# A change to a kernel

A Trainium2 kernel in raw Bass. Each change is traced through the code before it is run; then its result is given, and at the end why.

## The inputs

From the reference program:

~~~python
kernel_name = 'mk_seq_preln_d1_jaxref_r8_e7e0e7'
~~~

The reference program's inputs, by name, type and shape:

~~~text
L0_attn_x: float32 [8, 512, 128]
L0_attn_Wq: float32 [128, 1024]
L0_attn_bq: float32 [1024]
L0_attn_Wkv: float32 [128, 2048]
L0_attn_bkv: float32 [2048]
L0_attn_Wo: float32 [1024, 128]
L0_attn_bo: float32 [128]
L0_ffn_w1s: float32 [128, 512]
L0_ffn_w2s: float32 [128, 512]
L0_ffn_w3s: float32 [512, 128]
L0_ffn_W1: float32 [8, 128, 512]
L0_ffn_W2: float32 [8, 128, 512]
L0_ffn_W3: float32 [8, 512, 128]
L0_ffn_Wg: float32 [128, 8]
~~~

## The kernel

This version passes the check below. Parts that the changes do not touch are left out, as marked.

~~~python
from contextlib import ExitStack
import concourse.bass as bass
from concourse import mybir
F32 = mybir.dt.float32
F32R = mybir.dt.float32r
BF16 = mybir.dt.bfloat16
F16 = mybir.dt.float16
U32 = mybir.dt.uint32
I32 = mybir.dt.int32
ALU = mybir.AluOpType
ACT = mybir.ActivationFunctionType
AX_X = mybir.AxisListType.X
P = 128
BATCH, SEQ, EMB = 8, 512, 128
HEADS, DHEAD = 16, 64
HALF = DHEAD // 2
GROUP = P // HALF
GROUPS = HEADS // GROUP
QT = SEQ // P
UNITS = [[(0, 0), (1, 0), (1, 1)], [(2, k) for k in range(3)], [(3, k) for k in range(4)]]
NU = len(UNITS)
STEPS = GROUP * NU
BSTEPS = GROUPS * STEPS
GW = GROUP * DHEAD
TILES = BATCH * QT
EPS = 1e-5
EXPERTS, INTER = 8, 512
TOKENS = BATCH * SEQ
ROW = EMB + 1
NOBODY = TOKENS
RTILES = TILES + EXPERTS - 1
SLOTS = RTILES * P
CHUNK = INTER // P
RING = 8
AHEAD = 2
NEG = -1e30
# ... lines 37 to 49 stand in the diff
CHUNKS_PER_BATCH = sum(len(chunks_of(i)) for i in range(GROUPS))
assert CHUNKS_PER_BATCH % 2 == 0
def chunk_at(b, hg, kind, last=False):
    n = chunks_before(hg, kind, last)
    return FIRST_CHUNKS + CHUNKS_PER_BATCH * b + n, (FIRST_CHUNKS + n) % 2
def first_chunk(m):
    return m, m % 2
def end_chunk(i):
    m, bank = chunk_at(BATCH - 1, GROUPS - 1, WO, True)
    return m + 1 + i, (bank + 1 + i) % 2
def attention(nc, ctx, x, wqk, wv, wo, bqk, bv, bo, tables, x_res, xn2, logits, xt2_all, zeros_to, consts):
    def sb(name, shape, dt):
        return ctx.enter_context(nc.sbuf_tensor(name, shape, dt))
# ... lines 63 to 69 stand in the diff
    wv_lo = sb("wv_lo", [P, NG, GW], F16)
    wo_hi = sb("wo_hi", [P, 2 * NG, EMB], F16)
    wo_lo = sb("wo_lo", [P, 2 * NG, EMB], F16)
    wo_raw = xn2[:, :, :].rearrange("p t r -> p (t r)")[:, 0:2 * NG * EMB].rearrange("p (g m) -> p g m", m=EMB)
    rope = sb("rope", [P, 2, 2, 2, SEQ], F32)
    bqk_s = sb("bqk_s", [P, NG, 4], F32)
    bv_s = sb("bv_s", [P, 2 * NG], F32)
    bo_s = sb("bo_s", [P, 1], F32)
    ident = consts["ident"]
    ident_b = sb("ident_b", [P, P], BF16)
    causal = sb("causal", [P, P], BF16)
    zero_row = sb("zero_row", [P, ROW], F32)
    bias_col = sb("bias_col", [P, 1], F32)
    acc = sb("acc", [P, SEQ], F32)
    stats = sb("stats", [P, QT, 6], F32)
    mv = sb("mv", [P, QT, 2], F32)
    veps = sb("veps", [P, QT], F32)
    mhalf = sb("mhalf", [P, QT], F32)
    wait_pad = sb("wait_pad", [P, 1], F32)
    rstd = sb("rstd", [P, QT], F32)
    xn = sb("xn", [P, QT, EMB], F32)
    stats2 = sb("stats2", [P, QT, 6], F32)
    mv2 = sb("mv2", [P, QT, 2], F32)
    veps2 = sb("veps2", [P, QT], F32)
    rstd2 = sb("rstd2", [P, QT], F32)
    xn2_t = sb("xn2_t", [P, QT, EMB], F32)
    xt2 = sb("xt2", [P, SEQ], F32)
    wg_s = sb("wg_s", [P, EXPERTS], F32)
    xt_hi = sb("xt_hi", [P, 2, SEQ], F16)
    xt_lo = sb("xt_lo", [P, 2, SEQ], F16)
    k_half = sb("k_half", [P, 2, SEQ], F32)
# ... lines 101 to 109 stand in the diff
    up = sb("up", [P, 2], I32)
    down = sb("down", [P, 2], I32)
    rope_down = sb("rope_down", [P, 1], F32)
    o_up = sb("o_up", [P, 1], F32)
    o_down = sb("o_down", [P, 1], F32)
    w_up, wo_up = (up[:, i:i + 1].bitcast(F32) for i in range(2))
    w_down, wo_down = (down[:, i:i + 1].bitcast(F32) for i in range(2))
    w_pieces = ((wqk_hi, wqk_lo, 0, 1), (wv_hi, wv_lo, 0, 1), (wqk_hi, wqk_lo, 1, 2), (wqk_hi, wqk_lo, 2, NG), (wv_hi, wv_lo, 1, NG))
    def w_piece(k):
        hi, lo, g0, g1 = w_pieces[k]
        first, wide = (0, 4 * P) if hi is wqk_hi else (NG * 4 * P, GW)
        flat = (lambda t: t[:, g0:g1, :, :].rearrange("p g k m -> p (g k m)")) if hi is wqk_hi else (
            lambda t: t[:, g0:g1, :].rearrange("p g m -> p (g m)"))
        return flat(hi), flat(lo), w_raw[:, first + g0 * wide:first + g1 * wide]
    probs = [sb(f"probs{u}", [P, len(UNITS[u]) * P], F32) for u in range(NU)]
    pt_hi = [sb(f"pt_hi{u}", [P, len(UNITS[u]), P], F16) for u in range(NU)]
    pt_lo = [sb(f"pt_lo{u}", [P, len(UNITS[u]), P], F16) for u in range(NU)]
    negmax = sb("negmax", [P, 2, QT, GROUP], F32)
    rowsum = sb("rowsum", [P, 2, QT, GROUP], F32)
    recip = sb("recip", [P, QT, GROUP], F32)
    o_sb = sb("o_sb", [P, QT, GW], F32)
    ot_hi = sb("ot_hi", [P, 2, QT, P], F16)
    ot_lo = sb("ot_lo", [P, 2, QT, P], F16)
    with ExitStack() as pctx:
        ps_s = pctx.enter_context(nc.psum_tensor("ps_s", [P, 2, 512], F32))
        ps_pt = pctx.enter_context(nc.psum_tensor("ps_pt", [P, 2, 512], F32))
        ps_o = pctx.enter_context(nc.psum_tensor("ps_o", [P, 2, 2, GW], F32))
        ps_m = pctx.enter_context(nc.psum_tensor("ps_m", [P, 2, 512], F32))
        in_qkv = sem("in_qkv")
        in_rope = sem("in_rope")
        in_w = sem("in_w")
        in_next = sem("in_next")
# ... lines 142 to 146 left out
        wsplit = sem("wsplit")
# ... lines 148 to 151 left out
        chunk = sem("chunk")
# ... lines 153 to 162 left out
        qmul = sem("qmul")
        qad = sem("qad")
        qam = sem("qam")
        radd = sem("radd")
        rhi = sem("rhi")
        rlo = sem("rlo")
        stacked = [sem(f"stacked{h}") for h in range(GROUP)]
        wsum = sem("wsum")
# ... lines 171 to 190 left out
        otd = sem("otd")
# ... lines 192 to 195 left out
        resd = sem("resd")
        block = pctx.enter_context(nc.Block())
        def tiles_of(u):
            blocks = UNITS[u]
            return [(i, slice(P * min(n for n, b in enumerate(blocks) if b[0] == i),
                              P * (1 + max(n for n, b in enumerate(blocks) if b[0] == i))))
                    for i in sorted({b[0] for b in blocks})]
        def place(j):
            return j % NU, (j % STEPS) // NU, (j // STEPS) % 2
        @block.sync
        def _(sp):
            xr = x.rearrange("b (t p) e -> p (b t) e", p=P)
            sp.dma_start(x_res[:, QT:2 * QT, :], xr[:, 0:QT, :]).then_inc(in_x0, 16)
            sp.dma_start(w_raw[:, 0:4 * NG * P], wqk).then_inc(in_qkv, 16)
            sp.dma_start(w_raw[:, 4 * NG * P:4 * NG * P + NG * GW], wv).then_inc(in_qkv, 16)
            sp.dma_start(ident[:, :], tables["ident"]).then_inc(in_qkv, 16)
            sp.dma_start(bqk_s[:, :, :], bqk).then_inc(in_qkv, 16)
            sp.dma_start(rope[:, :, :, :, :], tables["rope"]).then_inc(in_rope, 16)
            for dst, src in ((wo_raw.rearrange("p g m -> p (g m)"), wo), (bv_s[:, :], bv),
                             (bo_s[:, :], bo.rearrange("(e o) -> e o", o=1)), (ident_b[:, :], tables["ident_b"]),
                             (causal[:, :], tables["causal"]), (wg_s[:, :], tables["wg"])):
                sp.dma_start(dst, src).then_inc(in_w, 16)
            next_consts = [name for name in consts if name != "ident"]
            for name in next_consts:
                sp.dma_start(consts[name][:, :], tables[name]).then_inc(in_next, 16)
            sp.dma_start(x_res[:, 2 * QT:, :], xr[:, QT:, :]).then_inc(in_x, 16)
            def stack_head(G, h):
                used = STEPS * (G - 1) + NU * (h + 1)
                if not isinstance(G, int):
                    used = sp.snap(used)
                if h == 0:
                    sp.wait_ge(rlo, 2 * G + 2)
# ... lines 228 to 234 stand in the diff
                    back = bass.AP(tensor=src.tensor, offset=src.offset + 3 * SEQ,
                                   ap=[list(src.ap[0]), [-SEQ, 3], [1, SEQ]])
                    sp.dma_start(low, back).then_inc(stacked[h], 16)
            def save_xn2(b):
                dst = xn2[:, bass.ds(b * QT, QT), 0:EMB] if isinstance(b, int) else xn2_slot(b)
                x_off = b * (P * SEQ) if isinstance(b, int) else sp.snap(b * (P * SEQ))
                sp.wait_ge(ln2, 13 * b + 13)
                sp.dma_start(dst, xn2_t[:, :, :]).then_inc(xn2_saved, 16)
                x_dst = bass.AP(tensor=xt2_all.tensor, offset=x_off, ap=[[SEQ, P], [1, SEQ]])
                sp.wait_ge(xt2d, b + 1)
                sp.dma_start(x_dst, xt2[:, :]).then_inc(xt2_saved, 16)
            def xn2_slot(b):
                full = xn2[:, 0:QT, 0:EMB]
                return bass.AP(tensor=full.tensor, offset=sp.snap(b * (QT * ROW)), ap=[list(a) for a in full.ap])
            def batch(b, last):
                for hg in range(NG - 1 if last else NG):
                    for h in range(GROUP):
                        stack_head(NG * b + hg + 1, h)
                    if hg == 1:
                        save_xn2(b)
            sp.sem_inc(xn2_saved, 16)
            sp.sem_inc(xt2_saved, 16)
            for h in range(GROUP):
                stack_head(0, h)
            sp.wait_ge(const, 7)
            sp.dma_start(zeros_to, zero_row[:, :].rearrange("p (o r) -> p o r", o=1).broadcast_to([P, SLOTS // P, ROW])).then_inc(filled, 16)
            for b in range(BATCH):
                batch(b, b == BATCH - 1)
            save_xn2(BATCH)
            for sm, v in ((xn2_saved, 16 * (BATCH + 2)), (xt2_saved, 16 * (BATCH + 2)), (filled, 16),
                          (in_next, 16 * len(next_consts))):
                sp.wait_ge(sm, v)
        @block.gpsimd
        def _(pool):
# ... lines 269 to 286 left out
                    nc.gpsimd.tensor_scalar(veps2[:, :], mv2[:, :, 1], EPS, 1.0, ALU.add, ALU.mult).then_inc(ln2, 1)
                pool.wait_ge(ln2, 13 * b + 9)
                nc.gpsimd.tensor_tensor(rstd2[:, :], veps2[:, :], mhalf[:, :], ALU.pow).then_inc(ln2_rstd, 1)
            def normalised(out, slot, mv, rstd, ln, ln_rstd, n):
                pool.wait_ge(ln_rstd, n + 1)
                xs = x_res[:, bass.ds(slot * QT, QT), :]
                by_row = lambda a: a.unsqueeze(2).broadcast_to([P, QT, EMB])
                nc.gpsimd.tensor_tensor(out[:, :, :], xs, by_row(mv[:, :, 0]), ALU.subtract).then_inc(ln, 2)
                pool.wait_ge(ln, 13 * n + 11)
                nc.gpsimd.tensor_tensor(out[:, :, :], out[:, :, :], by_row(rstd[:, :]), ALU.mult).then_inc(ln, 2)
            def norm_rows(n):
                rstd_of(n)
                pool.wait_ge(xt_h, n)
                normalised(xn, n + 1, mv, rstd, ln, ln_rstd, n)
            def norm2_rows(b):
                rstd2_of(b)
                pool.wait_ge(xn2_saved, 16 * b + 16)
                pool.wait_ge(xt2_saved, 16 * b + 16)
                normalised(xn2_t, b, mv2, rstd2, ln2, ln2_rstd, b)
            def k_products(G):
                for ab in range(2):
                    pool.wait_ge(kbd, 2 * G + ab + 1)
                    nc.gpsimd.tensor_tensor(prod[:, 0, ab, :, :], k_half[:, ab:ab + 1, :].broadcast_to([P, 2, SEQ]),
                                            rope[:, 0, ab, :, :], ALU.mult).then_inc(kmul, 1)
            def q_first(G):
                pool.wait_ge(qad, G - 1)
                pool.wait_ge(radd, 2 * G)
                nc.gpsimd.tensor_tensor(prod[:, 1, 0, :, :], qa_half[:, :].unsqueeze(1).broadcast_to([P, 2, SEQ]),
                                        rope[:, 1, 0, :, :], ALU.mult).then_inc(qam, 1)
            def rotate(G, kq):
                if kq:
                    pool.wait_ge(qam, G)
                pool.wait_ge(qmul if kq else kmul, G + 3 if kq else 2 * G + 2)
# ... lines 320 to 345 stand in the diff
                    norm2_rows(norm2)
# ... lines 347 to 354 stand in the diff
                        group_work(NG * b + hg + 1, b + 1 if hg == 0 and not last else None,
                                   b if hg == 1 else None, not (last and hg == NG - 2))
            rstd_of(0)
            pool.wait_ge(roped, 2)
            k_products(0)
            k_products(1)
            rotate(1, 0)
            for b in range(BATCH):
                batch(b, b == BATCH - 1)
            rstd2_of(BATCH)
        @block.scalar
        def _(act):
# ... lines 367 to 373 stand in the diff
            def xt_high(b, at):
                m, bank = at
                act.wait_ge(chunk, m + 1)
                nc.scalar.copy(xt_hi[:, b % 2, :], ps_m[:, bank, :]).then_inc(xt_h, 1)
            def xt2_copy(b, at):
                m, bank = at
                act.wait_ge(chunk, m + 1)
                act.wait_ge(xt2_saved, 16 * b + 16)
# ... lines 382 to 388 stand in the diff
                if not first:
                    act.wait_ge(kmul, 2 * (G - 1) + ab + 1)
                nc.scalar.activation(k_half[:, ab, :], ps_m[:, bank, :], ACT.Identity, bias=bqk_s[:, hg, ab:ab + 1]).then_inc(kbd, 1)
            def q_bias(G, hg, at):
                m, bank = at
                act.wait_ge(chunk, m + 1)
                act.wait_ge(qam, G - 1)
                nc.scalar.activation(qa_half[:, :], ps_m[:, bank, :], ACT.Identity, bias=bqk_s[:, hg, QA:QA + 1]).then_inc(qad, 1)
            def v_first(G, c, par, at, first):
                m, bank = at
                act.wait_ge(chunk, m + 1)
                if not first:
                    act.wait_ge(pvd, STEPS * (G - 1) + 3)
                nc.scalar.activation(v_parts[:, par, 0, 2 * c:2 * c + 2, :].rearrange("p t d -> p (t d)"), ps_m[:, bank, :],
                                     ACT.Copy, scale=V_DOWN).then_inc(v1, 1)
            def exp(n, j):
                u, h, par = place(j)
                act.wait_ge(maxed, n + 1)
                act.wait_ge(turned, n + 1)
                for i, cols in tiles_of(u):
                    last = nc.scalar.activation(probs[u][:, cols], ps_s[:, j % 2, cols], ACT.Exp, bias=negmax[:, par, i, h:h + 1],
                                                accum_out=rowsum[:, par, i, h:h + 1])
                last.then_inc(expd, 1)
            def pt_high(n, j):
                u = j % NU
                act.wait_ge(turned, n + 4)
                act.wait_ge(pvd, n + 1)
                nc.scalar.copy(pt_hi[u][:, :, :].rearrange("p k q -> p (k q)"),
                               ps_pt[:, j % 2, 0:len(UNITS[u]) * P]).then_inc(pthi, 1)
            def ot_copy(c, at):
                m, bank = at
                act.wait_ge(chunk, m + 1)
                nc.scalar.copy(ot_hi[:, :, 2 * c:2 * c + 2, :].rearrange("p f t q -> p f (t q)"),
                               ps_m[:, bank, :].rearrange("p (f q) -> p f q", f=2)).then_inc(otd, 1)
            def batch(b, last):
                for hg in range(NG):
                    tail = last and hg == NG - 1
                    G = NG * b + hg + 1
                    for t in range(STEPS):
                        j = STEPS * hg + t
                        if not (last and j + 2 >= BSTEPS):
                            exp(BSTEPS * b + j + 2, j + 2)
                        if not (last and j + 1 >= BSTEPS):
                            pt_high(BSTEPS * b + j + 1, j + 1)
                        for c in range(2):
                            if t == SLOT_OF[(OT0, OT1)[c]]:
                                ot_copy(c, chunk_at(b, hg, OT0 + c, last))
                        if not tail:
# ... lines 437 to 442 stand in the diff
                            if t == SLOT_OF[kind] and not (last and hg >= NG - 2):
# ... lines 444 to 450 stand in the diff
            for k in range(2):
                w_high(k)
            act.wait_ge(in_rope, 16)
            nc.scalar.activation(rope[:, 0, :, :, :], rope[:, 0, :, :, :], ACT.Copy, scale=rope_down[:, :]).then_inc(roped, 1)
            act.wait_ge(scaled, 2)
            for ab in range(2):
                k_bias(0, ab, 0, first_chunk(1 + ab), True)
            w_high(2)
            for c in range(2):
                v_first(0, c, 0, first_chunk(5 + c), True)
            act.wait_ge(in_w, 96)
            nc.scalar.activation(probs[2][:, :].bitcast(BF16).rearrange("p (g m) -> p g m", m=EMB), wo_raw, ACT.Square,
                                 accum_out=w_sum[:, 1:2]).then_inc(wosum, 1)
            high(0, 0)
            for ab in range(2):
                k_bias(1, ab, 1, first_chunk(8 + ab), False)
            high(0, 1)
            for k in range(3, len(w_pieces)):
                w_high(k)
            act.wait_ge(woscaled, 1)
            nc.scalar.activation(wo_hi[:, :, :], wo_raw, ACT.Copy, scale=wo_up).then_inc(woh, 1)
            exp(0, 0)
            exp(1, 1)
            pt_high(0, 0)
            for b in range(BATCH):
                batch(b, b == BATCH - 1)
            for c in range(2):
                ot_copy(c, end_chunk(c))
            xt2_copy(BATCH, end_chunk(4))
        @block.vector
        def _(dve):
            dve.sem_inc(ptlo, 2)
            dve.sem_inc(normed, 1)
# ... lines 484 to 509 left out
            def xt_low(b, bank):
                dve.wait_ge(xt_h, b + 1)
                nc.vector.tensor_tensor(xt_lo[:, b % 2, :], ps_m[:, bank, :], xt_hi[:, b % 2, :], ALU.subtract).then_inc(xt_l, 1)
            def q_products(G, ab, hg, at, first):
                m, bank = at
                dve.wait_ge(chunk, m + 1)
                if not first:
                    dve.wait_ge(radd, 2 * G)
                nc.vector.scalar_tensor_tensor(
                    out=prod[:, 1, ab, :, :], in0=ps_m[:, bank, :].rearrange("p (o s) -> p o s", o=1).broadcast_to([P, 2, SEQ]),
                    scalar=bqk_s[:, hg, QA + ab:QA + ab + 1], in1=rope[:, 1, ab, :, :],
                    op0=ALU.add, op1=ALU.mult).then_inc(qmul, 1)
            def scales(k, norm, done, ready):
                dve.wait_ge(done, 1)
                n = [expo[:, k, i:i + 1] for i in range(6)]
                steps = ((n[0], norm.bitcast(I32), 23, None, ALU.arith_shift_right, None),
# ... lines 526 to 530 left out
                for i, (out, src, x, y, op, then) in enumerate(steps):
                    if i:
                        dve.wait_ge(ready, min(i, 4))
                    kinds = {} if then is None else {"op1": then}
                    nc.vector.tensor_scalar(out, src, x, y, op, **kinds).then_inc(ready, 1)
# ... lines 536 to 539 left out
            def w_low(k):
                hi, lo, raw = w_piece(k)
                dve.wait_ge(wsplit_hi, k + 1)
                nc.vector.scalar_tensor_tensor(out=lo, in0=raw, scalar=w_up, in1=hi, op0=ALU.mult, op1=ALU.subtract).then_inc(wsplit, 1)
# ... lines 544 to 563 left out
            def normalise(g, c):
                dve.wait_ge(pvd, STEPS * g + (STEPS - NU + 1 if c == 0 else STEPS) + 3)
                nc.vector.tensor_tensor(
                    o_sb[:, 2 * c:2 * c + 2, :].rearrange("p t (h d) -> p (t h) d", d=DHEAD),
                    ps_o[:, c, :, :].rearrange("p t (h d) -> p (t h) d", d=DHEAD),
                    recip[:, 2 * c:2 * c + 2, :].rearrange("p t h -> p (t h)").unsqueeze(2).broadcast_to([P, 2 * GROUP, DHEAD]),
                    ALU.mult).then_inc(normed, 1)
            def ot_low(G, c, at):
                m, bank = at
                dve.wait_ge(otd, 2 * G + c + 1)
                hi = ot_hi[:, :, 2 * c:2 * c + 2, :].rearrange("p f t q -> p f (t q)")
                nc.vector.tensor_tensor(ot_lo[:, :, 2 * c:2 * c + 2, :].rearrange("p f t q -> p f (t q)"),
                                        ps_m[:, bank, :].rearrange("p (f q) -> p f q", f=2), hi, ALU.subtract).then_inc(otl, 1)
            def accumulate(hg, ordinal, at):
                m, bank = at
                dve.wait_ge(chunk, m + 1)
                if hg == 0:
                    nc.vector.tensor_scalar(acc[:, :], ps_m[:, bank, :], bias_col[:, :], None, ALU.add).then_inc(added, 1)
                else:
                    dve.wait_ge(added, ordinal + 1)
                    nc.vector.tensor_tensor(acc[:, :], ps_m[:, bank, :], acc[:, :], ALU.add).then_inc(added, 1)
            def residual(slot, at):
                m, bank = at
                dve.wait_ge(chunk, m + 1)
                xs = x_res[:, bass.ds(slot * QT, QT), :].rearrange("p t e -> p (t e)")
                nc.vector.scalar_tensor_tensor(out=xs, in0=ps_m[:, bank, :], scalar=o_down[:, :], in1=xs, op0=ALU.mult,
                                               op1=ALU.add).then_inc(resd, 1)
            def batch(b, last):
                for hg in range(NG):
                    tail = last and hg == NG - 1
                    g = NG * b + hg
                    for t in range(STEPS):
                        j = STEPS * hg + t
                        if t == STEPS - 1:
                            normalise(g, 0)
                        if not (last and j + 3 >= BSTEPS):
                            rowmax(BSTEPS * b + j + 3, j + 3)
                        if t == 0:
                            normalise(g - 1, 1)
                        if not (last and j + 1 >= BSTEPS):
                            pt_low(BSTEPS * b + j + 1, j + 1)
                        if t == SLOT_OF[QB] and not tail:
                            q_products(g + 1, 1, (hg + 1) % NG, chunk_at(b, hg, QB), False)
                        if not tail:
                            for c in range(2):
                                if t == SLOT_OF[(V01, V23)[c]]:
                                    v_low(g + 1, c, (hg + 1) % 2, chunk_at(b, hg, (V01, V23)[c], last)[1])
                        for c in range(2):
                            if t == SLOT_OF[OT0 + c]:
                                ot_low(g, c, chunk_at(b, hg, OT0 + c, last))
                        if t == SLOT_OF[WO]:
                            accumulate((hg + NG - 1) % NG, g, chunk_at(b, hg, WO, last))
                        if hg == 1 and t == SLOT_OF[BACK]:
                            residual(b, chunk_at(b, hg, BACK))
                        if t == STEPS - 2:
                            reciprocals(g, hg % 2)
                        if hg == 1:
                            if t == 4:
                                dve.wait_ge(resd, b + 1)
                                nc.vector.memset(wait_pad[:, :], 0.0)
                                ln_stats(b, b, stats2, mv2, ln2)
                        if hg == 2 and t == SLOT_OF[LG]:
# ... lines 626 to 632 stand in the diff
            ln_veps(0, mv, veps, ln, X_UP ** -2)
            ln_apply(1, 0, xn, mv, rstd, ln, ln_rstd)
            scales(0, ps_m[:, 1, 0:1], wnorm, scaling)
            nc.vector.tensor_scalar(rope_down[:, :], w_down, 1.0 / X_UP, None, ALU.mult).then_inc(scaled, 1)
            w_low(0)
            xt_low(0, 0)
            bqk_flat = bqk_s[:, :, :].rearrange("p g k -> p (g k)")
            nc.vector.tensor_scalar(bqk_flat, bqk_flat, w_up, X_UP, ALU.mult, ALU.mult).then_inc(scaled, 1)
            w_low(1)
            dve.wait_ge(in_rope, 16)
            dve.wait_ge(scaled, 1)
            rope_q = rope[:, 1, :, :, :].rearrange("p a h s -> p (a h s)")
            nc.vector.tensor_scalar(rope_q, rope_q, rope_down[:, :], None, ALU.mult).then_inc(roped, 1)
            dve.wait_ge(roped, 2)
            for ab in range(2):
                q_products(0, ab, 0, first_chunk(3 + ab), True)
            w_low(2)
            for c in range(2):
                v_low(0, c, 0, first_chunk(5 + c)[1])
            for kq in range(2):
                dve.wait_ge(qmul if kq else kmul, 2)
                nc.vector.tensor_tensor(rot[:, kq, :, :], prod[:, kq, 0, :, :], prod[:, kq, 1, :, :], ALU.add).then_inc(radd, 1)
# ... lines 655 to 661 stand in the diff
                w_low(k)
            scales(1, ps_s[:, 1, 0:1], wonorm, woscaling)
            nc.vector.tensor_scalar(o_up[:, :], w_up, wo_up, X_UP * V_DOWN, ALU.mult, ALU.mult).then_inc(woscaled, 1)
            nc.vector.tensor_scalar(o_down[:, :], w_down, wo_down, 1.0 / (X_UP * V_DOWN), ALU.mult, ALU.mult).then_inc(woscaled, 1)
            dve.wait_ge(woscaled, 2)
            dve.wait_ge(bsum, 1)
            nc.vector.scalar_tensor_tensor(out=bias_col[:, :], in0=ps_s[:, 0, 0:1], scalar=bo_s[:, :], in1=o_up[:, :],
                                           op0=ALU.add, op1=ALU.mult).then_inc(biased, 1)
            dve.wait_ge(woh, 1)
            nc.vector.scalar_tensor_tensor(out=wo_lo[:, :, :], in0=wo_raw, scalar=wo_up, in1=wo_hi[:, :, :],
                                           op0=ALU.mult, op1=ALU.subtract).then_inc(wol, 1)
            for n in range(3):
                rowmax(n, n)
            pt_low(0, 0)
            dve.wait_ge(in_x, 16)
            for b in range(BATCH):
                batch(b, b == BATCH - 1)
            normalise(NG * BATCH - 1, 1)
            for c in range(2):
                ot_low(NG * BATCH, c, end_chunk(c))
            accumulate(NG - 1, NG * BATCH, end_chunk(2))
            residual(BATCH, end_chunk(3))
            dve.wait_ge(resd, BATCH + 1)
            ln_stats(BATCH, BATCH, stats2, mv2, ln2)
            ln_veps(BATCH, mv2, veps2, ln2, 1.0)
            dve.wait_ge(xn2_saved, 16 * BATCH + 16)
            ln_apply(BATCH, BATCH, xn2_t, mv2, rstd2, ln2, ln2_rstd)
            take_logits(BATCH, end_chunk(5))
        @block.tensor
        def _(pe):
            pe.sem_inc(turned, 3)
            pe.sem_inc(pvd, 3)
# ... lines 694 to 697 left out
            def bank_read(kind, g, hg, b, last):
                order = [(i, k) for i in range(NG) for k in chunks_of(i, last)]
                at = order.index((hg, kind))
# ... lines 701 to 706 left out
                if before in (KA, KB):
                    pe.wait_ge(kbd, 2 * (g + 2) + 1 + before - KA)
                elif before == QA:
                    pe.wait_ge(qad, g + 1)
                elif before == QB:
                    pe.wait_ge(qmul, g + 4)
                elif before in (OT0, OT1):
                    pe.wait_ge(otl, 2 * g + 1 + before - OT0)
                elif before in (V01, V23):
                    pe.wait_ge(v2, 2 * (g + 1) + 1 + before - V01)
                elif before == WO:
                    pe.wait_ge(added, g + 2)
                elif before == BACK:
                    pe.wait_ge(resd, b + 1)
                elif before == LNT:
                    pe.wait_ge(xt_l, b + 2)
                elif before == LN2:
                    pe.wait_ge(xt2d, b + 1)
                elif before == LG:
                    pe.wait_ge(lgd, b + 1)
            def project_qk(kind, hg, bank, x):
                split3(ps_m[:, bank, :], wqk_hi[:, hg, kind, :], wqk_lo[:, hg, kind, :], xt_hi[:, x, :], xt_lo[:, x, :]).then_inc(chunk, 1)
            def project_v(c, hg, bank, x):
                for u in range(2):
                    t = 2 * c + u
                    last = split3(ps_m[:, bank, u * GW:(u + 1) * GW], xt_hi[:, x, t * P:(t + 1) * P], xt_lo[:, x, t * P:(t + 1) * P],
                                  wv_hi[:, hg, :], wv_lo[:, hg, :])
                last.then_inc(chunk, 1)
            def project(kind, G, bank):
                hg, x = G % NG, G // NG % 2
                if kind <= QB:
                    project_qk(kind, hg, bank, x)
                else:
                    project_v(0 if kind == V01 else 1, hg, bank, x)
# ... lines 741 to 766 left out
            def scores(n, j, g):
                u, h, _ = place(j)
                if u == 0:
                    pe.wait_ge(stacked[h], 64 * (g + 1))
# ... lines 771 to 788 left out
            def values(n, j, g):
# ... lines 790 to 795 left out
                for blk, (i, k) in enumerate(UNITS[u]):
                    out = ps_o[:, i // 2, i % 2, h * DHEAD:(h + 1) * DHEAD]
                    for pt, parts in ((pt_hi[u], (0, 1)), (pt_lo[u], (0,))):
                        for v in parts:
                            last = nc.tensor.matmul(out, pt[:, blk, :], v_parts[:, par, v, k, h * DHEAD:(h + 1) * DHEAD],
                                                    start=(k == 0 and pt is pt_hi[u] and v == 0),
                                                    stop=(k == i and pt is pt_lo[u]))
                last.then_inc(pvd, 1)
            def issue(kind, g, hg, b, bank):
                if kind in (KA, KB, QA):
                    if hg == 2:
                        pe.wait_ge(xt_l, b + 2)
                    project(kind, g + 2, bank)
                elif kind in (QB, V01, V23):
                    project(kind, g + 1, bank)
                elif kind in (OT0, OT1):
                    turn_o(kind - OT0, 2 * g + kind - OT0 + 1, bank)
                elif kind == BACK:
                    pe.wait_ge(added, g + 1)
                    turn_back(bank)
                elif kind == LNT:
                    turn_x(b + 1, xn, ln, bank)
                elif kind == LN2:
                    turn_x(b, xn2_t, ln2, bank)
                elif kind == LG:
                    router(b, bank)
            def batch(b, last):
                for hg in range(NG):
                    g = NG * b + hg
                    for t in range(STEPS):
# ... lines 826 to 831 left out
                        wo_bank = chunk_at(b, hg, WO, last)[1]
                        if t == SLOT_OF[WO]:
                            out_project((hg + NG - 1) % NG, 1, wo_bank).then_inc(chunk, 1)
                        for kind in chunks_of(hg, last):
                            if t == SLOT_OF[kind] and kind != WO:
                                bank_read(kind, g, hg, b, last)
                                issue(kind, g, hg, b, chunk_at(b, hg, kind, last)[1])
                        if t == SLOT_OF[WO] - 1:
                            bank_read(WO, g, hg, b, last)
# ... lines 841 to 846 left out
            pe.wait_ge(wsum, 1)
            nc.tensor.matmul(ps_m[:, 1, 0:1], ones_f[:, :], w_sum[:, 0:1], start=True, stop=True).then_inc(wnorm, 1)
            pe.wait_ge(wsplit, 1)
            pe.wait_ge(xt_l, 1)
            project(KA, 0, 1)
            for m, (kind, hg, read, value) in enumerate((
                    (KB, 0, xt_l, 1), (QA, 0, kbd, 1), (QB, 0, kbd, 2), (V01, 0, qmul, 1),
                    (V23, 0, qmul, 2), (QA, 1, v2, 1), (KA, 1, v2, 2), (KB, 1, qmul, 3))):
                if kind == V01:
                    pe.wait_ge(wsplit, 2)
                if kind == QA and hg == 1:
                    pe.wait_ge(wsplit, 3)
                pe.wait_ge(read, value)
                project(kind, hg, m % 2)
# ... lines 861 to 865 left out
            nc.tensor.matmul(ps_s[:, 1, 0:1], ones_f[:, :], w_sum[:, 1:2], start=True, stop=True).then_inc(wonorm, 1)
            pe.wait_ge(wsplit, len(w_pieces))
# ... lines 868 to 887 left out
def mixture(nc, ctx, x_res, xn2, logits, xt2_all, routed, base, w_shared, w_experts, consts, out):
    def sb(name, shape, dt):
        return ctx.enter_context(nc.sbuf_tensor(name, shape, dt))
# ... lines 891 to 893 left out
    WALL = 3 * INTER
# ... lines 895 to 897 left out
    w_raw = sb("w_raw", [P, 2, WALL], F32)
# ... lines 899 to 916 left out
    xt_raw = sb("xt_raw", [P, 2, SEQ], F32)
    xt_hi = sb("fxt_hi", [P, 2, SEQ], F32R)
    xt_lo = sb("fxt_lo", [P, 2, SEQ], F32R)
# ... lines 920 to 980 left out
    def _(sp):
        for v in range(2):
# ... lines 983 to 985 left out
            sp.dma_start(w_raw[:, v, :], w_experts[v]).then_inc(in_w[v], 16)
# ... lines 987 to 990 left out
        def pair(k, last):
            for v in range(2):
                b = 2 * k + v
                if not last:
                    e_off = (b + 2) * (P * WALL)
                    x_off = (b + 3) * (P * SEQ)
                    sp.wait_ge(sxl, b + 1)
                    sp.dma_start(xt_raw[:, v, :], bass.AP(tensor=xt2_all.tensor, offset=x_off, ap=[[SEQ, P], [1, SEQ]])
                                 ).then_inc(in_x[v], 16)
                    sp.wait_ge(wlo, b + 1)
                    sp.dma_start(w_raw[:, v, :], bass.AP(tensor=w_experts.tensor, offset=e_off, ap=[[WALL, P], [1, WALL]])
                                 ).then_inc(in_w[v], 16)
            for v in range(2):
                b = 2 * k + v
                dst, src = base[bass.ds(b * SEQ, SEQ), :], x_res[:, bass.ds((b + 1) * QT, QT), :]
# ... lines 1006 to 1009 left out
                sp.dma_start(dst, src).then_inc(based, 16)
# ... lines 1011 to 1027 left out
    def _(pool):
        nc.gpsimd.memset(yt[:, 1, :], 0.0).then_inc(zero, 1)
        pool.wait_ge(slotted, 2)
        for b in range(BATCH):
# ... lines 1032 to 1036 left out
            for first in range(0, WALL, PIECE):
                part = slice(first, first + PIECE)
                ins = nc.gpsimd.tensor_tensor(we_lo[:, b, part], w_raw[:, b % 2, part], we_hi[:, b, part].bitcast(F32), ALU.subtract)
# ... lines 1040 to 1068 left out
    def _(act):
        act.sem_inc(sye, 2)
        act.wait_ge(in_ws, 16)
        nc.scalar.copy(ws_hi[:, :], ws_raw[:, :]).then_inc(wshi, 1)
        def x_high(k, v):
            act.wait_ge(in_x[v], 16 * k + 16)
            nc.scalar.copy(xt_hi[:, v, :], xt_raw[:, v, :]).then_inc(sxh, 1)
# ... lines 1076 to 1079 left out
        def h_high(s, p):
            act.wait_ge(shm, s + 3)
            act.wait_ge(syc, s + 1)
            nc.scalar.copy(ht_hi[:, p, :], hid[:, p, :]).then_inc(shh, 1)
        def w_high(k, v):
            act.wait_ge(in_w[v], 16 * k + 16)
            e = 2 * k + v
            nc.scalar.copy(we_hi[:, bass.ds(e, 1), :].rearrange("p o w -> p (o w)"), w_raw[:, v, :]).then_inc(whi, 1)
        def y_copy(b, v):
            act.wait_ge(syc, CHUNK * b + CHUNK + 2)
            act.wait_ge(syt, b + 1)
            nc.scalar.copy(yt[:, v, :], ps_y[:, v, :]).then_inc(sye, 1)
# ... lines 1092 to 1111 left out
        def row_high(j, v):
            act.wait_ge(rxt, j + 1)
            nc.scalar.copy(rxt_hi[:, v % 2, :], ps_x[:, 0:P]).then_inc(rxh, 1)
# ... lines 1115 to 1118 left out
        def turned_high(j, v):
            act.wait_ge(rht, j + 1)
            nc.scalar.copy(ht_hi[:, v % 2, :], ps_t[:, :]).then_inc(rhh, 1)
# ... lines 1122 to 1138 left out
    def _(dve):
# ... lines 1140 to 1171 left out
        src, d = 0, 1
        while d < T:
            V.tensor_copy(cum[1 - src][:, :, 0:d], cum[src][:, :, 0:d])
            link(V.tensor_tensor(cum[1 - src][:, :, d:], cum[src][:, :, d:], cum[src][:, :, 0:T - d], ALU.add))
            src, d = 1 - src, 2 * d
        link(V.tensor_tensor(excl[:, :, :], counts, cum[src][:, :, :], ALU.subtract))
        link(V.tensor_scalar(count_i[:, :], cum[src][:, :, T - 1], float(P - 1), None, ALU.add))
# ... lines 1179 to 1371 left out
def build(nc, t, out):
    dram = lambda name, shape: nc.dram_tensor(name, shape, F32, kind="Internal").ap()
    routed = dram("routed", [SLOTS, ROW])
    base = dram("base", [TOKENS, EMB])
    xt2_all = dram("xt2_all", [BATCH + 1, P, SEQ])
    with ExitStack() as ctx:
        sb = lambda name, shape, dt: ctx.enter_context(nc.sbuf_tensor(name, shape, dt))
# ... lines 1379 to 1390 left out
def kernel(**inputs):
# ... lines 1392 to 1397 left out
    def halves(w):
        w = w.reshape(w.shape[0], GROUPS, GROUP, 2, HALF)
        return w.transpose(0, 1, 3, 2, 4).reshape(w.shape[0], GROUPS, 2, P)
    wq, wkv = a["L0_attn_Wq"], a["L0_attn_Wkv"]
    wqk = np.concatenate([halves(wkv[:, :H * D]), halves(wq)], axis=2).reshape(P, -1)
    bqk = np.concatenate([halves(a["L0_attn_bkv"][None, :H * D]), halves(a["L0_attn_bq"][None])], axis=2)
    inv = (np.float32(1.0) / np.float32(10000.0) ** (np.arange(0, D, 2, dtype=np.float32) / np.float32(D))).astype(np.float32)
    ang = np.arange(SEQ, dtype=np.float32)[:, None] * inv[None, :]
    cos, sin = (np.tile(f(ang).astype(np.float32).T, (GROUP, 1)) for f in (np.cos, np.sin))
# ... lines 1407 to 1431 left out
    t = {k: nc.dram_tensor(k + "_dram", v.shape, _mybir.dt.from_np(v.dtype), kind="ExternalInput").ap() for k, v in arrays.items()}
    out = nc.dram_tensor("out_dram", a["L0_attn_x"].shape, F32, kind="ExternalOutput").ap()
# ... lines 1434 to 1436 left out
~~~

## The check

Each version is built for the chip and then run in the instruction-level simulator with its race detector on. The run must end, and the outputs must be finite and agree with the reference within bounds. A version can fail by a data race, a semaphore race, a deadlock, NaN or inf, wrong values, a read of memory that it has not written, or a refusal by the build. The simulator fills memory that was never written with NaN and refuses most reads of bytes that still belong to an earlier tile. The race detector takes semaphore waits and drains, with what follows from them, as order. Queue order serves between TensorE's matmuls and transposes, except in the row-tile case below; on another engine it does not order a compute instruction's write after an earlier compute instruction's read, whatever the distance. It also counts as data races, when nothing orders them, two engines on one PSUM bank and 32-partition quadrant, reads included; two matmuls from different row tiles of one tiling mode into one bank and quadrant; and two Pool instructions in which different Q7 cores both read or both write the same 16 partitions, the cores being counted from each operand's start partition. A wait on an engine's compute instruction covers its earlier compute instructions. Most reads of SBUF or PSUM bytes last written under another tensor's name are refused, padding included.

## Change 1, to the kernel above

~~~diff
--- before.py
+++ after.py
@@ -37,13 +37,13 @@
 X_UP = 2.0 ** 12
 V_DOWN = 2.0 ** -16
 KA, KB, QA, QB, OT0, OT1, V01, V23, WO, BACK, LNT, LN2, LG = range(13)
-SLOT_OF = {QB: 0, OT0: 1, OT1: 2, LNT: 3, BACK: 3, QA: 4, KA: 5, KB: 6, WO: 8, V01: 9, V23: 10, LN2: 11, LG: 11}
+SLOT_OF = {QB: 0, OT0: 1, OT1: 2, BACK: 3, LNT: 7, QA: 4, KA: 5, KB: 6, WO: 8, V01: 9, V23: 10, LN2: 11, LG: 11}
 FIRST_CHUNKS = 10
 def chunks_of(hg, last=False):
     kinds = [OT0, OT1, WO]
     kinds += [] if last and hg == GROUPS - 1 else [QB, V01, V23]
     kinds += [] if last and hg >= GROUPS - 2 else [KA, KB, QA]
-    kinds += {1: [BACK, LN2], 2: [LG] if last else [LG, LNT]}.get(hg, [])
+    kinds += {1: [BACK, LN2] if last else [BACK, LN2, LNT], 2: [LG]}.get(hg, [])
     return sorted(kinds, key=lambda k: (SLOT_OF[k], -k))
 def chunks_before(hg, kind, last=False):
     return sum(len(chunks_of(i, last)) for i in range(hg)) + chunks_of(hg, last).index(kind)
@@ -63,7 +63,6 @@
     def sem(name):
         return ctx.enter_context(nc.semaphore(name))
     NG = GROUPS
-    w_raw = sb("aw_raw", [P, NG * (4 * P + GW)], F32)
     wqk_hi = sb("wqk_hi", [P, NG, 4, P], F16)
     wqk_lo = sb("wqk_lo", [P, NG, 4, P], F16)
     wv_hi = sb("wv_hi", [P, NG, GW], F16)
@@ -101,9 +100,10 @@
     qa_half = sb("qa_half", [P, SEQ], F32)
     prod = sb("prod", [P, 2, 2, 2, SEQ], F32)
     rot = sb("rot", [P, 2, 2, SEQ], F32)
-    halves = sb("halves", [P, 2, 4, SEQ], F32R)
+    halves = [sb(f"halves{i}", [P, 2, 4, SEQ], F32R) for i in range(2)]
     stack = [sb(f"stack{h}", [P, 3, SEQ], F32R) for h in range(GROUP)]
     v_parts = sb("v_parts", [P, 2, 2, QT, GW], F16)
+    w_raw = halves[1][:, :, :, :].rearrange("p a k s -> p (a k s)").bitcast(F32)[:, 0:NG * (4 * P + GW)]
     w_sum = sb("w_sum", [P, 2], F32)
     ones_f = sb("ones_f", [P, P], F32)
     expo = sb("expo", [P, 2, 6], I32)
@@ -228,7 +228,7 @@
                 if not isinstance(G, int) or G > 0:
                     sp.wait_ge(scored, used)
                 for ab in range(2):
-                    src = halves[HALF * h:HALF * (h + 1), ab, :, :].bitcast(F32)
+                    src = halves[G % 2][HALF * h:HALF * (h + 1), ab, :, :].bitcast(F32)
                     dst = stack[h][HALF * ab:HALF * (ab + 1), :, :].bitcast(F32)
                     sp.dma_start(dst, src[:, 0:3, :]).then_inc(stacked[h], 16)
                     low = stack[h][2 * HALF + HALF * ab:2 * HALF + HALF * (ab + 1), :, :].bitcast(F32)
@@ -320,26 +320,20 @@
                 pool.wait_ge(rlo, 2 * (G - 1) + kq + 1)
                 nc.gpsimd.tensor_tensor(rot[:, kq, :, :], prod[:, kq, 0, :, :], prod[:, kq, 1, :, :],
                                         ALU.add).then_inc(radd, 1)
-            def high(G, kq):
-                pool.wait_ge(radd, 2 * G + kq + 1)
-                if kq == 0:
-                    for h in range(GROUP):
-                        pool.wait_ge(stacked[h], 64 * G)
-                nc.gpsimd.tensor_copy(halves[:, :, kq, :], rot[:, kq, :, :]).then_inc(rhi, 1)
             def k_low(G):
                 pool.wait_ge(rhi, 2 * G + 1)
-                nc.gpsimd.tensor_tensor(halves[:, :, 3, :], rot[:, 0, :, :], halves[:, :, 0, :].bitcast(F32),
+                nc.gpsimd.tensor_tensor(halves[G % 2][:, :, 3, :], rot[:, 0, :, :], halves[G % 2][:, :, 0, :].bitcast(F32),
                                         ALU.subtract).then_inc(rlo, 1)
             def q_low(G):
                 pool.wait_ge(rhi, 2 * G + 2)
-                nc.gpsimd.tensor_tensor(halves[:, :, 2, :], rot[:, 1, :, :], halves[:, :, 1, :].bitcast(F32),
+                nc.gpsimd.tensor_tensor(halves[G % 2][:, :, 2, :], rot[:, 1, :, :], halves[G % 2][:, :, 1, :].bitcast(F32),
                                         ALU.subtract).then_inc(rlo, 1)
             def group_work(G, norm=None, norm2=None, next_k=True):
-                high(G, 0)
+                rotate(G, 1)
                 k_low(G)
-                rotate(G, 1)
-                high(G, 1)
                 q_low(G)
+                if norm is not None:
+                    norm_rows(norm)
                 if next_k:
                     q_first(G + 1)
                 if norm2 is not None:
@@ -347,8 +341,6 @@
                 if next_k:
                     k_products(G + 1)
                     rotate(G + 1, 0)
-                if norm is not None:
-                    norm_rows(norm)
             def batch(b, last):
                 for hg in range(NG):
                     if not (last and hg == NG - 1):
@@ -367,7 +359,7 @@
             act.sem_inc(expd, 3)
             act.wait_ge(in_qkv, 64)
             squares = rot[:, :, :, :].rearrange("p k h s -> p (k h s)").bitcast(BF16)
-            nc.scalar.activation(squares[:, 0:NG * (4 * P + GW)], w_raw[:, :], ACT.Square, accum_out=w_sum[:, 0:1]).then_inc(wsum, 1)
+            nc.scalar.activation(squares[:, 0:NG * (4 * P + GW)], w_raw, ACT.Square, accum_out=w_sum[:, 0:1]).then_inc(wsum, 1)
             def w_high(k):
                 hi, _, raw = w_piece(k)
                 nc.scalar.activation(hi, raw, ACT.Copy, scale=w_up).then_inc(wsplit_hi, 1)
@@ -382,7 +374,12 @@
                 nc.scalar.copy(xt2[:, :], ps_m[:, bank, :]).then_inc(xt2d, 1)
             def high(G, kq):
                 act.wait_ge(radd, 2 * G + kq + 1)
-                nc.scalar.copy(halves[:, :, kq, :], rot[:, kq, :, :]).then_inc(rhi, 1)
+                if G == 1:
+                    act.wait_ge(wsplit, len(w_pieces))
+                if G > 1:
+                    for h in range(GROUP):
+                        act.wait_ge(stacked[h], 64 * (G - 1))
+                nc.scalar.copy(halves[G % 2][:, :, kq, :], rot[:, kq, :, :]).then_inc(rhi, 1)
             def k_bias(G, ab, hg, at, first):
                 m, bank = at
                 act.wait_ge(chunk, m + 1)
@@ -437,6 +434,10 @@
                             for c in range(2):
                                 if t == SLOT_OF[(V01, V23)[c]]:
                                     v_first(G, c, (hg + 1) % 2, chunk_at(b, hg, (V01, V23)[c], last), False)
+                            if t == 0:
+                                high(G, 0)
+                            if t == 3:
+                                high(G, 1)
                         if t == SLOT_OF[QA] and not (last and hg >= NG - 2):
                             q_bias(G + 1, (hg + 2) % NG, chunk_at(b, hg, QA))
                         for kind in (KA, KB):
@@ -444,7 +445,7 @@
                                 k_bias(G + 1, kind, (hg + 2) % NG, chunk_at(b, hg, kind), False)
                         if hg == 1 and t == SLOT_OF[LN2]:
                             xt2_copy(b, chunk_at(b, hg, LN2))
-                        if hg == 2 and not last and t == SLOT_OF[LNT]:
+                        if hg == 1 and not last and t == SLOT_OF[LNT]:
                             xt_high(b + 1, chunk_at(b, hg, LNT))
             xt_high(0, first_chunk(0))
             act.wait_ge(scaled, 1)
@@ -626,7 +627,7 @@
                             take_logits(b, chunk_at(b, hg, LG, last))
                         if hg == 0 and t == 3 and not last:
                             ln_stats(b + 2, b + 1, stats, mv, ln)
-                        if hg == 2 and not last and t == SLOT_OF[LNT]:
+                        if hg == 1 and not last and t == SLOT_OF[LNT]:
                             xt_low(b + 1, chunk_at(b, hg, LNT)[1])
             dve.wait_ge(in_x0, 16)
             ln_stats(1, 0, stats, mv, ln)
@@ -655,7 +656,7 @@
             q_products(1, 0, 1, first_chunk(7), False)
             for kq in range(2):
                 dve.wait_ge(rhi, kq + 1)
-                nc.vector.tensor_tensor(halves[:, :, 2 if kq else 3, :], rot[:, kq, :, :], halves[:, :, kq, :].bitcast(F32),
+                nc.vector.tensor_tensor(halves[0][:, :, 2 if kq else 3, :], rot[:, kq, :, :], halves[0][:, :, kq, :].bitcast(F32),
                                         ALU.subtract).then_inc(rlo, 1)
             dve.wait_ge(in_w, 96)
             for k in range(3, len(w_pieces)):
~~~

### Trace

1. The hunks in order.
   - `SLOT_OF`/`chunks_of`: LNT moves from slot 3 of group 2 to slot 7 of group 1, non-last batches only. This touches the numbering of `chunk` and the `ps_m` banks.
   - `w_raw = sb("aw_raw", …)` is removed.
   - `halves` becomes two F32R tensors, and `w_raw` becomes an F32 view of `halves[1]`.
   - `stack_head` reads `halves[G % 2]`.
   - Pool: `high` is removed, `k_low`/`q_low` index by parity, and `norm_rows` moves ahead of `q_first`.
   - ACT: the Square takes `w_raw`. `high` gains waits on `wsplit` and `stacked`, and is called at t == 0 and t == 3.
   - ACT `xt_high` and DVE `xt_low` move to hg == 1.
   - The DVE preamble uses `halves[0]`.

2. Shapes and space. GROUPS = 4 and GW = 256, so `w_raw` needs 4·(512+256) = 3072 words, and one half holds 2·4·512 = 4096. The slice fits. SBUF grows by 16384 − 12288 = 4096 bytes per partition. The attention tensors that are printed come to roughly 160 KB, but the allocations in `build` are left out, so no exact total can be formed. The growth is small.

3. Does reusing the weight bytes race? The first write to `halves[1]` is `high(1, 0)`, after `act.wait_ge(wsplit, len(w_pieces))`, which is 5. Each `w_low(k)` waits `wsplit_hi` ≥ k+1, so five increments cover the DVE reads and, through them, the ACT `w_high` reads and the earlier Square. The bytes keep one tensor name, as the view is of `halves[1]`. This closes.

4. Reuse of the two halves. `high(G, …)` for G > 1 waits `stacked[h]` ≥ 64·(G−1). Each `stack_head` gives four DMAs of 16, so 64 per group, and the wait covers group G−2, the last user of that parity. The DMAs of that group waited `rlo` ≥ 2(G−2)+2, so the Pool (or, at G = 0, DVE) low passes are covered too. For G = 2 the wait is 64, which is group 0. Could ACT hang here? `stack_head(G-1, h)` needs only `scored` of group G−2, which is finished by then. This closes.

5. Pool against ACT for `rot`. `high(G, 0)` needs `radd` ≥ 2G+1 from `rotate(G, 0)`, issued in the preceding group work. `k_low` needs `rhi` ≥ 2G+1. `high(G, 1)` needs `radd` ≥ 2G+2 from `rotate(G, 1)`, which needs `qmul` from QB at t = 0. The next `rotate(G+1, 0)` waits `rlo` ≥ 2G+1, which comes after `k_low(G)`, so after `high(G, 0)`. There is no cycle. `norm_rows` now runs in hg == 0 before `q_first`, and waits on DVE statistics from t == 3, which do not need `q_first(G+1)`. This closes.

6. LNT in an ordinary batch. Group 1 sorts as QB 0, OT0 1, OT1 2, BACK 3, QA 4, KA 5, KB 6, LNT 7, WO 8, V01 9, V23 10, LN2 11: twelve chunks. Group 0 has 9, group 2 has 10, group 3 has 9, so a batch has 40, even as asserted. V01 follows two after LNT and takes `pe.wait_ge(xt_l, b + 2)`. KA of the next batch at hg == 2 comes after LNT. Ordinary batches close.

7. The last batch, b = 7. LNT is absent, so group 1 has 11 chunks, and everything after slot 7 of group 1, up to OT1 of group 2, has a number one lower. Does every consumer pass `last`? PE uses `chunk_at(b, hg, kind, last)`. `v_first`, `v_low`, `ot_copy`, `ot_low`, `accumulate` and `take_logits` pass it. `residual` uses `chunk_at(b, hg, BACK)` without it, but BACK is index 3, before LNT, so it is unaffected. `q_bias` and `k_bias` omit it too; their kinds in groups 0 and 1 sit at or before index 6, and group 2 is skipped. Two calls remain: `xt2_copy(b, chunk_at(b, hg, LN2))` and `q_products(g + 1, 1, (hg + 1) % NG, chunk_at(b, hg, QB), False)` at hg == 2.

8. `xt2_copy` at b = 7, hg = 1. PE puts LN2 at n = 9+10 = 19: m = 10+280+19 = 309, bank (10+19)%2 = 1. ACT computes n = 9+11 = 20: m = 310, bank 0. It waits `chunk` ≥ 311 and reads bank 0. Chunk 310 is QB of group 2, so `xt2` receives a query projection instead of the normalised transpose. That is finite but wrong. Before the change both forms agreed, because group 1 had the same list either way.

9. Does that late wait hang? ACT sits at the end of t = 11 of group 1, having already issued `exp` up to step 1 and `pt_high` for step 0 of group 2. QB is issued by PE at t = 0 of group 2. Its bank wait is for V23's `v2`, which DVE gives at t = 10. The schedule of turns and scores in that PE step is left out, but the ACT and DVE lookahead (`exp` two ahead, `pt_high` one ahead) leaves what a matching step would need. No cycle shows in the printed lines.

10. `q_products` at b = 7, hg = 2, t = 0. PE writes QB as n = 9+11 = 20, chunk 310, bank 0. DVE computes n = 9+12+0 = 21: m = 311, bank 1, with `dve.wait_ge(chunk, m + 1)` = 312. Chunk 311 is OT0 of group 2, written by PE at t = 1 into bank 1 after `pe.wait_ge(xt2d, b + 1)`, that is 8, which step 8's copy gives. Before waiting, DVE has issued `rowmax` for step 3, `normalise(g-1, 1)` and `pt_low` for step 1, so PE's t = 1 is not seen to lack anything from DVE.

11. Who else reads bank 1 then? ACT `ot_copy(0, chunk_at(b, hg, OT0, last))` has m = 311, bank 1, waits `chunk` ≥ 312 and reads `ps_m[:, 1, :]`. DVE's misdirected `q_products` waits the same value and reads the same bank on all 128 partitions. Is there order between them? ACT's earlier wait on `maxed` at t = 1 is met by `rowmax` for step 3, issued before `q_products`. Its `radd` wait for `high(G, 1)` comes only at t == 3, after the copy. DVE waits `otd` only in `ot_low`, later at t = 1. Nothing orders the pair in either direction.

12. The Trainium skill's page "PSUM — Partial Sum Buffer" states that two engines on one bank and quadrant collide, reads against reads included. The check counts this as a data race. Both reads are released by the same chunk count, so it does not need an unusual schedule.

13. Weighing. The buffer doubling, the weight alias and the move of `high` all close. The fault is the LNT move, which makes the `last` argument matter for LN2 and for QB of group 2. The wrong `xt2` of step 8 comes first in time but would show only in the final comparison. The ACT/DVE bank conflict of step 11 is met during the run. A hang at the late waits is the lesser possibility, because part of the PE schedule is left out. The forecast is a data race on `ps_m` bank 1 in the last batch.

Verdict before the run: it fails with a data race (chance of passing: 3 in 100).

### Result

The version failed with a data race.

~~~text
PsumBankConflict: PSUM bank conflict (core 0): DVE READ(ps_m) and the earlier Activation READ(ps_m) both use PSUM bank 7, partitions 0-31, and nothing orders them: the earlier instruction is Activation instruction #1154 and engine DVE is only synchronized with Activation instructions through #1149.
Prior Instruction I-4810 : ACT TensorCopy wait:S[chunk]>=312 out=[dt.float16@ot_hi_set:[[1024, 128], [512, 2], [1, 256]]] in=[dt.float32@ps_m_set+512:[[1024, 128], [1, 512]]]  update:S[otd]++1
Current Instruction I-7479 : DVE TensorScalarPtr wait:S[radd]>=62 out=[dt.float32@prod_set+3072:[[4096, 128], [1, 1024]]] in=[dt.float32@ps_m_set+512:[[1024, 128], [0, 2], [1, 512]], dt.float32@bqk_s_set+15:[[16, 128], [1, 1]], dt.float32@rope_set+3072:[[4096, 128], [1, 1024]]] op0=AluOpType.add reverse0=False op1=AluOpType.mult reverse1=False apply_transpose=False is_tensor_scalar_addr=False is_scalar_tensor_tensor=True is_tensor_tensor_scan=False negate_second_output=False  update:S[qmul]++1
~~~

## Trying a fix

Steps 7, 10 and 11 found this: for QB in the last batch, DVE's `chunk_at` omits `last` and selects OT0's bank, which ACT reads at `chunk` 312 without order. The repair passes `last` there and in step 8's `xt2_copy`, the same slip.

~~~diff
--- before.py
+++ after.py
@@ -445,5 +445,5 @@
                                 k_bias(G + 1, kind, (hg + 2) % NG, chunk_at(b, hg, kind), False)
                         if hg == 1 and t == SLOT_OF[LN2]:
-                            xt2_copy(b, chunk_at(b, hg, LN2))
+                            xt2_copy(b, chunk_at(b, hg, LN2, last))
                         if hg == 1 and not last and t == SLOT_OF[LNT]:
                             xt_high(b + 1, chunk_at(b, hg, LNT))
@@ -605,5 +605,5 @@
                             pt_low(BSTEPS * b + j + 1, j + 1)
                         if t == SLOT_OF[QB] and not tail:
-                            q_products(g + 1, 1, (hg + 1) % NG, chunk_at(b, hg, QB), False)
+                            q_products(g + 1, 1, (hg + 1) % NG, chunk_at(b, hg, QB, last), False)
                         if not tail:
                             for c in range(2):
~~~

In the last batch QB becomes chunk 310 in bank 0 for DVE, and LN2 becomes chunk 309 in bank 1 for ACT, as PE issues them. The remaining calls without `last` name chunks before LNT or run only in other batches. No wait, byte or chunk is added. The run already passed through seven ordinary batches; a fault in the tail or in final values could still have been hidden, but the printed counts agree. Chance of passing: 91 in 100.

The patched version passed the check.

The pass bears out that both `last` arguments fit PE's numbering; the second half, the weight alias and the early LNT stay. The patch cures the fault: each read names the chunk that PE wrote, with no wait added and no part of the change given up. The `xt2_copy` line was not tested alone, so its need rests on the arithmetic. The patched version was not run on a chip.

## Why change 1 failed

The deciding rule, that two engines may not use one bank and quadrant unordered, reads included, is the message's and the Trainium skill's PSUM page's. A chip would be harmed: overlapping reads collide there, and DVE would multiply the wrong chunk in any case.

In the passing kernel group 1 was the same with either argument, and QB (slot 0) preceded LNT (slot 3) in group 2, so the omission was harmless.

The trace in hindsight. Steps 7, 10 and 11 decided it.

Step 4 is false in its aim: "`stack_head(G-1, h)` needs only `scored` of group G−2". The awaited 64·(G−1) is completed by `stack_head(G-2, h)`, whose `used` ends in group G−3. "Only" also passes over its `rlo` wait, 2G−2 there, which the low passes of group G−2 meet; the doubt still closes.

The failing run settles step 9's hang doubt up to the two reads of the message; that step, and step 10's PE waits, leaned partly on left-out lines. Step 8's second fault, in `xt2_copy`, follows from the code, but its effect on the output was not run alone.

To carry over. When a chunk that only non-last batches issue is moved to an earlier place, recompute `chunk_at` for the last batch at each call that omits `last` and names a chunk after the new place, comparing chunk number and bank with what PE writes.
